# A change to a kernel

A Trainium2 kernel in raw Bass. Each change is traced through the code before it is run; then its result is given, and at the end why.

## The inputs

From the reference program:

~~~python
kernel_name = 'mk_prb_d2_jaxref_r8_84cf0d'
~~~

The reference program's inputs, by name, type and shape:

~~~text
L0_attn_x: float32 [8, 256, 128]
L0_attn_Wq: float32 [128, 128]
L0_attn_Wk: float32 [128, 128]
L0_attn_Wv: float32 [128, 128]
L0_attn_Wo: float32 [128, 128]
L0_attn_bo: float32 [128]
L0_attn_planes_T: float32 [8, 32]
L0_attn_protos_T: float32 [4, 16]
L0_attn_logit_temp: float32 []
L0_ffn_router_w: float32 [128, 8]
L0_ffn_router_b: float32 [8]
L0_ffn_w1: float32 [8, 128, 1024]
L0_ffn_b1: float32 [8, 1024]
L0_ffn_w2: float32 [8, 512, 128]
L0_ffn_b2: float32 [8, 128]
L1_attn_W_q: float32 [128, 128]
L1_attn_W_k: float32 [128, 128]
L1_attn_W_v: float32 [128, 128]
L1_attn_W_b: float32 [128, 4]
L1_attn_conv_w_q: float32 [128, 4]
L1_attn_conv_w_k: float32 [128, 4]
L1_attn_conv_w_v: float32 [128, 4]
L1_attn_fir_short_w: float32 [4, 32, 3]
L1_attn_fir_long_w: float32 [4, 32, 31]
L1_attn_W_fuse1: float32 [512, 256]
L1_attn_b_fuse1: float32 [256]
L1_attn_W_fuse2: float32 [256, 16]
L1_attn_b_fuse2: float32 [16]
L1_attn_others_log_tau: float32 [4]
L1_attn_norm_w: float32 [32]
L1_attn_W_o: float32 [128, 128]
L1_ffn_router_kernel_DE: float32 [128, 8]
L1_ffn_kernel_gating_EDF: float32 [8, 128, 256]
L1_ffn_kernel_up_EDF: float32 [8, 128, 256]
L1_ffn_kernel_down_EFD: float32 [8, 256, 128]
~~~

## The kernel

This version passes the check below. Parts that the changes do not touch are left out, as marked.

~~~python
import numpy as np
import concourse.bass as bass
from concourse import mybir
from contextlib import ExitStack
F32 = mybir.dt.float32
BF16 = mybir.dt.bfloat16
I32 = mybir.dt.int32
ALU = mybir.AluOpType
ACT = mybir.ActivationFunctionType
AX = mybir.AxisListType.X
NT = 16
NB = 8
T = 2048
EPS = 1e-5
NTL = (23, 39)
NPO = 14
ISQ8 = 1.0 / float(np.sqrt(np.float32(8.0)))
class Waits:
    def __init__(self, e):
        self.e = e
        self.past = {}
    def wait_ge(self, event, more=None):
        sem, value = event if more is None else (event, more)
        if value > self.past.get(id(sem), 0):
            self.past[id(sem)] = value
            self.e.wait_ge(sem, value)
    def wait_all(self, events):
        for event in events:
            self.wait_ge(event)
class Count:
    def __init__(self, sem):
        self.sem = sem
        self.n = 0
    def after(self, instruction):
        instruction.then_inc(self.sem, 1)
        self.n += 1
        return (self.sem, self.n)
    @property
    def last(self):
        return (self.sem, self.n)
class Fills:
    def __init__(self, filled, drained):
        self.filled, self.drained = filled, drained
        self.count = [0] * 8
        self.holder = [None] * 8
        self.of, self.before = {}, {}
    def plan(self, step, *banks):
        k = banks[0]
        self.count[k] += 1
        self.of[step] = (k, self.count[k])
        self.before[step] = {self.holder[b]: 0 for b in banks if self.holder[b] is not None}
        for b in banks:
            self.holder[b] = step
    def bank(self, step):
        return self.of[step][0]
    def free(self, step):
        return [self.empty(s) for s in self.before[step]]
    def full(self, step):
        k, n = self.of[step]
        return (self.filled[k], n)
    def empty(self, step):
        k, n = self.of[step]
        return (self.drained[k], n)
def merged(lists):
    order = []
    for k, steps in enumerate(lists):
        for i, s in enumerate(steps):
            order.append(((i + 0.5) / len(steps), k, i, s))
    order.sort(key=lambda x: x[:3])
    return [s for _, _, _, s in order]
def weighted(steps, weight, others):
    total = sum(weight(s) for s in steps)
    res, seen, k = [], 0.0, 0
    for s in steps:
        res.append(s)
        seen += weight(s)
        while k < len(others) and (k + 1) * total <= seen * len(others) + 1e-9 * total:
            res.append(others[k])
            k += 1
    return res + others[k:]
def pipelined(steps, n):
    lags = [lag for _, lag in steps]
    return [(name, m - lag) for m in range(n + max(lags)) for name, lag in steps if 0 <= m - lag < n]
def order_one():
    attn = []
    for m in range(NB + 2):
        a, b, c = m, m - 1, m - 2
        now = []
        if m == 0:
            now += [("proj", 0), ("ds", 0)]
        if c >= 0:
            now += [("sc", c, 0)]
        if a < NB:
            now += [("lmm", a, 0), ("kv", a), ("exp", a, 0)]
        if m == 0:
            now += [("experts", 0)] + [("scatter", n) for n in range(12)]
        if c >= 0:
            now += [("sc", c, 1)]
        if 0 <= b < NB:
            now += [("bucket", b)]
        if c >= 0:
            now += [("mt", c)]
        if a < NB:
            now += [("lmm", a, 1)]
            if a % 2 and a // 2 < 4:
                now += [("q", a // 2, 0), ("q", a // 2, 1)]
            now += [("fin", a, 0)]
        if m == 0:
            now += [("scatter", n) for n in range(12, NT)]
        if 0 <= b < NB:
            now += [("turn", b)]
        if c >= 0:
            now += [("pair", c, 0)]
        if c == NB - 1:
            now += [("rt", 1, 0)]
        if a < NB:
            now += [("exp", a, 1)]
        if a + 1 < NB:
            now += [("proj", a + 1)]
        if c >= 0:
            now += [("pair", c, 1), ("av", c, 0), ("half", c, 0)]
        if a < NB:
            now += [("fin", a, 1)]
        if c >= 0:
            now += [("av", c, 1), ("half", c, 1), ("norm", c)]
        attn += now
    at = attn.index(("lmm", 0, 1))
    attn[at:at] = [("bias", c) for c in range(3)]
    ffn = pipelined((("g0", 2), ("h0", 1), ("t0", 2), ("x0", 0), ("y0", 2)), NTL[0])
    lo, hi = attn.index(("lmm", 1, 0)), int(len(attn) * 0.88)
    one = attn[:lo] + merged([attn[lo:hi], ffn]) + [("weights1",)]
    nback, nln, rest = 0, 0, attn[hi:]
    for i, s in enumerate(rest):
        if s == ("norm", NB - 1):
            one += [("back0", n) for n in range(nback, NT)]
            nback = NT
        one.append(s)
        want = int((NT - 2) * min(1.0, (i + 1) / (0.6 * len(rest))))
        while nback < want and ("norm", nback // 2) in one:
            one.append(("back0", nback))
            nback += 1
        while nln < 4 and nback >= 4 * nln + 4 and ("norm", 2 * nln + 1) in one and (nln < 3 or s == ("norm", NB - 1)):
            one.append(("ln1", nln))
            nln += 1
    assert nback == NT and nln == 4 and one.index(("ln1", 2)) < one.index(("rt", 1, 0))
    return one + [("rt", 1, 1)]
class Pool:
    def __init__(self, units):
        self.units = {u: -1 for u in units}
    def take(self, at, until, n):
        order = sorted(self.units, key=lambda u: (max(self.units[u], -1), u))[:n]
        assert all(self.units[u] < at for u in order), (at, self.units)
        for u in order:
            self.units[u] = until
        return order
def order_two():
    A = []
# ... lines 158 to 170 left out
    fin = [[("fin", u, c) for c in range(2)] for u in range(2)]
    for m, at in enumerate((16, 31, 36)):
        a = A.index(rec[at]) + 1
        A[a:a + 11] = merged([A[a:a + 11], gs[m] + (fin[0] if m == 1 else [])])
    last = gs[3] + fin[1]
    def spread(lo, hi, steps):
        a, b = A.index(lo) + 1, A.index(hi)
        A[a:b] = merged([A[a:b], steps])
# ... lines 179 to 181 left out
    ffn = pipelined((("y1", 4), ("g1", 2), ("t1", 3), ("h1", 1), ("x1", 0)), NTL[1])
    lo, hi = A.index(("kb",)) + 1, A.index(rec[27])
# ... lines 184 to 191 left out
    at = {s: i for i, s in enumerate(one)}
    wide, single = Pool([(0, 1), (2, 3), (4, 5)]), Pool([(6,), (7,)])
    def small(step, s):
        psum.plan(step, *single.take(at[s], at[s], 1)[0])
# ... lines 196 to 200 left out
        elif s[0] in ("lmm", "sc", "pair"):
# ... lines 202 to 207 left out
        elif s[0] in ("kv", "q", "bucket", "turn", "mt", "av", "half", "h0"):
# ... lines 209 to 217 left out
        elif s[0] in ("ln1", "ds"):
# ... lines 219 to 229 left out
        elif s[0] in ("pj", "gr", "hid", "lg", "fin", "h1"):
            psum.plan(s, ring % 3)
            ring += 1
        elif s[0] in ("bi", "bo", "r1") or (s[0] == "r0" and s[1]):
# ... lines 234 to 244 left out
        elif s[0] in ("t1", "y1"):
            psum.plan(s, psum.bank(("g1", s[1])))
def build(nc, io, out):
    ctx = ExitStack()
    with ctx:
        def sem(name):
            return ctx.enter_context(nc.semaphore(name))
        def sb(name, shape, dt=F32):
            return ctx.enter_context(nc.sbuf_tensor(name, shape, dt))
        ONE, TWO = order_one(), order_two()
        ps = ctx.enter_context(nc.psum_tensor("ps", [128, 4096], F32))
        psum = Fills([sem(f"filled{i}") for i in range(8)], [sem(f"drained{i}") for i in range(8)])
        plan_banks(psum, ONE, TWO)
        def bank(step):
            return ps[:, 512 * psum.bank(step):512 * psum.bank(step) + 512]
        def unit(step):
            return ps[:, 512 * psum.bank(step):512 * psum.bank(step) + 1024]
        def s_full(step):
            return psum.filled[psum.bank(step)]
        def s_empty(step):
            return psum.drained[psum.bank(step)]
        X = sb("X", [128, NT, 128])
        XT = sb("XT", [128, T])
        ident = sb("ident", [128, 128])
        cst = sb("cst", [128, 512])
        mask8, maskGL = cst[:, 0:16], cst[:, 16:80]
        wdesc, jio, rm, thr, low = cst[:, 80:88], cst[:, 88:128], cst[:, 128:256], cst[:, 260:276], cst[:, 276:277]
        onesb = sb("onesb", [128, 128], BF16)
        UTb = sb("UTb", [128, 128], BF16)
        OHb = sb("OHb", [128, 128], BF16)
        ohT = sb("ohT", [24, 40], BF16)
        small = sb("small", [128, 1900])
        KV1 = sb("KV1", [128, 768])
        BIGN = 45526
        BIG = sb("BIG", [128, BIGN])
        cursor, scur = [0], [0]
        def take(n):
            a = cursor[0]
            cursor[0] += n
            assert cursor[0] <= BIGN, cursor
            return BIG[:, a:a + n]
        def tiny(n):
            a = scur[0]
            scur[0] += n
            assert scur[0] <= 1900
            return small[:, a:a + n]
# ... lines 291 to 301 left out
        SS = [take(512) for _ in range(2)]
        ST = [take(512) for _ in range(2)]
        XS = [take(128) for _ in range(4)]
        XsT = [take(128) for _ in range(2)]
        YS = [take(128) for _ in range(3)]
        ZR = take(512)
        GA = [ZR[:, 128 * k:128 * k + 128] for k in range(4)]
# ... lines 309 to 314 left out
        bo_b, rw = take(128), take(8)
        b12w = take(1152)
        b12f = b12w[0:24, :]
        b12 = take(576)[0:24, :].bitcast(BF16)
        bpart = take(192)[0:24, :].bitcast(BF16)
        QT = take(2 * T).rearrange("p (u t) -> p u t", u=2)
        KV = take(NT * 256).rearrange("p (n c) -> p n c", n=NT)
        TH = take(1024).rearrange("p (g t) -> p g t", g=4)
        P = [take(2048) for _ in range(3)]
# ... lines 324 to 326 left out
        BV = [take(16 * 9 + 24) for _ in range(2)]
        bz = [take(512).rearrange("p (u q s) -> p u q s", u=2, q=2) for _ in range(2)]
        EX = take(4096)
        ET = [EX[:, 1024 * k:1024 * k + 1024] for k in range(4)]
        AT, ATT = b12w[:, 0:256], b12w[:, 256:512]
        Wproj = take(512)
        XN0 = EX[:, 2048:4096].rearrange("p (n d) -> p n d", n=NT)
        cursor[0] = shared
        WGUf, WDNf = take(8 * 512), take(8 * 2 * 128)
        WGU = WGUf.rearrange("p (e n) -> p e n", e=8)
        WDN = WDNf.rearrange("p (e j n) -> p e j n", e=8, j=2)
        VP = take(8 * 286).rearrange("p (b t) -> p b t", b=8)
        Vh = take(2048)
        VBh = take(2048)
        XN1 = VBh.rearrange("p (n d) -> p n d", n=NT)
        KQT = take(4096)
        KNh = take(2048)
        LT = take(2048)
        TT = take(2048)
        early = cursor[0]
        take(8240)
        FS, FL, DEL = take(2048), take(2048), take(2048)
        cursor[0] = early
        ACC = take(2048)
        PT = [take(1024) for _ in range(4)]
        cursor[0] = early
        PRE = [take(8 * 259).rearrange("p (b t) -> p b t", b=8) for _ in range(2)]
        Y = take(2048)
        TMP = take(2048)
        cursor[0] = early
        DELf = take(2048)
        HID = take(4096).rearrange("p (m t) -> p m t", m=2)
# ... lines 359 to 362 left out
        FSh, FLh = kbT, qnT
        st6 = tiny(96).rearrange("p (n k) -> p n k", n=NT)
        mv = tiny(32).rearrange("p (n k) -> p n k", n=NT)
        rs, isc, mhalf = tiny(16), tiny(2), tiny(64)
        lg, oh, oh2, oh1, ex8 = (tiny(128).rearrange("p (n e) -> p n e", n=NT) for _ in range(5))
        l2 = oh
        mx8, m8b, m2 = tiny(16), tiny(16), tiny(16)
        pos, posi, exi, exf = tiny(32), tiny(32).bitcast(I32), tiny(40).bitcast(I32), tiny(40)
        MX = [tiny(64) for _ in range(2)]
# ... lines 372 to 375 left out
        ssq, rn, be, upd = tiny(64), tiny(64), tiny(64), tiny(64)
        S = KV1[:, 0:256].rearrange("p (b k) -> p b k", b=8)
        Rr = KV1[:, 256:512].rearrange("p (b k) -> p b k", b=8)
        Ur = KV1[:, 512:768].rearrange("p (b k) -> p b k", b=8)
        def v3(a):
            return a.rearrange("p (c k) -> p c k", k=32)
        def c4(a):
            return a.rearrange("p (b n k) -> p b n k", b=8, n=8)
        def fv(a):
            return a.rearrange("p (b t) -> p b t", b=8)
        def b4(a):
            return a.rearrange("p (b k) -> p b k", b=4)
        def bc_last(ap, n):
            return ap.rearrange("p (n o) -> p n o", o=1).to_broadcast([128, ap.shape[1], n])
        def bc_mid(ap, n):
            return ap.rearrange("p (o e) -> p o e", o=1).to_broadcast([128, n, ap.shape[1]])
        def last4(ap, n):
            return ap.rearrange("p b (n o) -> p b n o", o=1).to_broadcast([128, 8, 2, n])
        def part(a, m):
            return fv(a)[:, :, 64 * m:64 * m + 64]
        def part4(a, m):
            return c4(a)[:, :, 2 * m:2 * m + 2, :]
# ... lines 398 to 403 left out
        outf = out.rearrange("(n p) d -> p n d", p=128)
        def gate_views(m):
            lv = LGv[:, :, 2 * m:2 * m + 2, :]
            return lv, lv[:, :, :, 0:3], [lv[:, :, :, 8 + k] for k in range(4)]
        def blocks(i, w):
            v = DEL[:, 32 * i:32 * i + 1]
            return bass.AP(v.tensor, v.offset, [list(v.ap[0]), [528, 2], [1024, 2], [1, w]])
# ... lines 411 to 414 left out
        ZERO_ALL = [16 * 6, 16 * 10]
        d_scat = [sem(f"d_scatter{i}") for i in range(2)]
        SCAT_ALL = [16 * 16, 16 * 32]
# ... lines 418 to 422 left out
        def ys_stored(n):
            return [(d_ys[k], 16 * ((n - k + 2) // 3)) for k in range(3)]
        pool_made, pb_ready = sem("pool_made"), sem("pb_ready")
        ZERO, ONES, UT, BV1, WQP0, WQP, MPAD0 = 1, 3, 4, 6, 7, 8, 9
        moments_ready, rstd_ready, xn_ready = sem("moments_ready"), sem("rstd_ready"), sem("xn_ready")
        isc_ready = sem("isc_ready")
        oh_ready, pos_ready, ex_ready = sem("oh_ready"), sem("pos_ready"), sem("ex_ready")
# ... lines 430 to 436 left out
        heads_ready, sq_ready, ssq_ready, rnorm_ready, norm_ready = (sem(n) for n in ("heads_ready", "sq_ready", "ssq_ready", "rnorm_ready", "norm_ready"))
# ... lines 438 to 442 left out
        skip_done, sum_ready, square_ready, var_ready, rms_ready, ot_ready = (sem(n) for n in ("skip_done", "sum_ready", "square_ready", "var_ready", "rms_ready", "ot_ready"))
        steps_v, tanh1_ready = sem("steps_v"), sem("tanh1_ready")
        block = ctx.enter_context(nc.Block())
        @block.sync
        def _(e):
# ... lines 448 to 451 left out
            def clear(L):
                rows = XSd[L].rearrange("(n p) d -> p n d", p=128)
                w.wait_ge(pool_made, ZERO)
                for n in range(0, NTL[L], 4):
                    k = min(4, NTL[L] - n)
                    e.dma_start(rows[:, n:n + k, :], ZR[:, 0:128 * k].rearrange("p (n d) -> p n d", n=k)).then_inc(d_zero[L], 16)
# ... lines 458 to 476 left out
            def fetch(L, j):
                J = j + NTL[0] * L
                w.wait_ge(d_scat[L], SCAT_ALL[L])
                if J >= 4:
                    w.wait_ge(psum.full(("h0", J - 4) if J - 4 < NTL[0] else ("h1", J - 4 - NTL[0])))
                e.dma_start(XS[J % 4], XSd[L][128 * j:128 * j + 128, :]).then_inc(d_xs[J % 4], 16)
            def store(L, j):
                J = j + NTL[0] * L
                w.wait_ge(psum.empty(("y1" if L else "y0", j)))
                e.dma_start(YSd[L][128 * j:128 * j + 128, :], YS[J % 3]).then_inc(d_ys[J % 3], 16)
# ... lines 487 to 508 left out
        def _(e):
            w = Waits(e)
            reg = {}
            def layernorm(name, c, base):
                step = (name, c)
                for j in range(4):
                    w.wait_ge(xn_ready, base + 4 * c + j + 1)
                    if j == 0:
                        w.wait_ge(d_c, C_ALL)
                        w.wait_all(psum.free(step))
                    src = (XN1 if base else XN0)[:, 4 * c + j, :]
                    t = e.transpose(bank(step)[:, 128 * j:128 * j + 128], src, ident[:, :])
                t.then_inc(s_full(step), 1)
            def router(L, weights, name, chunks):
                step = ("rt", L)
                for c in chunks:
                    if c == 0:
                        w.wait_all(psum.free(step))
                    w.wait_ge(psum.empty((name, c)))
                    for i in range(4 * c, 4 * c + 4):
                        t = e.matmul(bank(step)[:, 8 * i:8 * i + 8], XT[:, 128 * i:128 * i + 128], weights, start=True, stop=True)
                if c == 3:
                    t.then_inc(s_full(step), 1)
            def dispatch(L):
                step = ("ds", L)
                w.wait_ge(pool_made, UT)
                w.wait_all(psum.free(step))
                w.wait_ge(oh_ready, L + 1)
                e.matmul(bank(step)[:, 0:128], UTb[:, :], OHb[:, :], start=True, stop=True)
                e.matmul(bank(step)[:, 128:256], onesb[:, :], OHb[:, :], start=True, stop=True).then_inc(s_full(step), 1)
# ... lines 539 to 547 left out
            def sorted_in(step, J):
                w.wait_ge(d_xs[J % 4], 16 * (J // 4 + 1))
                w.wait_all(psum.free(step))
                e.transpose(bank(step)[:, 0:128], XS[J % 4], ident[:, :]).then_inc(s_full(step), 1)
            for s in ONE:
# ... lines 553 to 660 left out
                elif k == "norm":
                    b = s[1]
                    w.wait_ge(psum.empty(("half", b, 1)))
                    w.wait_all(psum.free(s))
                    for i in range(2):
# ... lines 666 to 675 left out
                elif k == "g0":
                    j = s[1]
                    w.wait_ge(ex_ready, 1)
                    w.wait_ge(d_w1, W1_ALL)
                    w.wait_ge(bias_ready, 3)
                    w.wait_ge(psum.empty(("h0", j)))
                    reg[j] = e.value_load(exi[0:1, j:j + 1], min_val=0, max_val=7)
                    for step, o in ((("f0a", j), 0), (("f0g", j), 512)):
                        w.wait_all(psum.free(step))
                        e.matmul(bank(step)[:, :], XsT[j % 2], W1[:, bass.ds(reg[j] * 1024 + o, 512)], start=True, stop=False)
                        e.matmul(bank(step)[:, :], ohT[:, j:j + 1].to_broadcast([24, 128]), b12[:, o:o + 512],
                                 start=False, stop=True).then_inc(s_full(step), 1)
                elif k == "t0":
                    j = s[1]
# ... lines 690 to 694 left out
                elif k == "y0":
# ... lines 696 to 698 left out
                    for i in range(4):
                        e.matmul(bank(s)[:, 0:128], ST[j % 2][:, 128 * i:128 * i + 128], W2r[:, bass.ds(reg[j] * 512 + 128 * i, 128)],
                                 start=(i == 0), stop=False)
                    e.matmul(bank(s)[:, 0:128], ohT[:, j:j + 1].to_broadcast([24, 128]), b12[:, 1024:1152],
                             start=False, stop=True).then_inc(s_full(s), 1)
                elif k == "ds":
                    dispatch(0)
# ... lines 706 to 710 left out
            def products(step, u, parts, n):
                for b in range(4):
                    for h in range(4):
                        r = slice(32 * h, 32 * h + 32)
                        for k, (lhs, rhs) in enumerate(parts):
                            t = e.matmul(bank(step)[r, 32 * b:32 * b + 32], c4(lhs)[r, 4 * u + b, n, :], rhs[r, 4 * u + b, :],
                                         start=(k == 0), stop=(k == len(parts) - 1))
                t.then_inc(s_full(step), 1)
            for s in TWO:
# ... lines 720 to 812 left out
                elif k == "g1":
# ... lines 814 to 818 left out
                    reg[j] = e.value_load(exi[0:1, j:j + 1], min_val=0, max_val=7)
                    e.matmul(bank(s)[:, :], XsT[(NTL[0] + j) % 2], WGUf[:, bass.ds(reg[j] * 512, 512)], start=True, stop=True).then_inc(s_full(s), 1)
                elif k == "t1":
                    j = s[1]
# ... lines 823 to 834 left out
        def _(e):
# ... lines 836 to 838 left out
            def settle():
                w.wait_ge(own.last)
            def to_heads(dst, src):
                return e.transpose(dst, src)
            def normalise(XN, c, k):
                for i in range(4 * c, 4 * c + 4):
                    own.after(e.bn_stats(st6[:, i, :], X[:, i, :]))
                    settle()
                    own.after(e.bn_aggr(mv[:, i, :], st6[:, i, :]))
                settle()
                e.tensor_scalar(rs[:, 4 * c:4 * c + 4], mv[:, 4 * c:4 * c + 4, 1], EPS, None, ALU.add).then_inc(moments_ready, 1)
                w.wait_ge(rstd_ready, k + c + 1)
                for i in range(4 * c, 4 * c + 4):
                    e.tensor_scalar(XN[:, i, :], X[:, i, :], mv[:, i, 0:1], rs[:, i:i + 1], ALU.subtract, ALU.mult).then_inc(xn_ready, 1)
            def first_max(src, m, dst):
                own.after(e.tensor_reduce(m, src, AX, ALU.max))
                settle()
                own.after(e.tensor_tensor(dst, src, bc_last(m, 8), ALU.is_equal))
                settle()
                own.after(e.tensor_tensor(dst, dst, bc_mid(wdesc, NT), ALU.mult))
                settle()
                own.after(e.tensor_reduce(m8b, dst, AX, ALU.max))
                settle()
                own.after(e.tensor_tensor(dst, dst, bc_last(m8b, 8), ALU.is_equal))
                settle()
            def count(L, masks):
                OHe = KV1[:, 0:128]
                if L == 0:
                    own.after(e.tensor_copy(en(OHe), masks[0]))
                else:
                    own.after(e.tensor_tensor(en(OHe), masks[0], masks[1], ALU.add))
                settle()
                e.tensor_copy(OHb[:, :], OHe).then_inc(oh_ready, 1)
            def dispatch(L, masks):
                OHe, INC, G, CM = KV1[:, 0:128], KV1[:, 128:256], KV1[:, 256:384], KV1[:, 384:768]
                te, end = exf[:, 0:8], exf[:, 8:16]
                step = ("ds", L)
                w.wait_ge(psum.full(step))
                own.after(e.tensor_tensor_scan(INC, rm, bank(step)[:, 128:256], 0.0, ALU.mult, ALU.add))
                settle()
                own.after(e.tensor_tensor(G, INC, bank(step)[:, 128:256], ALU.subtract))
                settle()
                e.tensor_tensor(G, G, bank(step)[:, 0:128], ALU.add).then_inc(s_empty(step), 1)
                own.after(e.tensor_tensor(e3(CM[:, 0:128]), e3(INC)[:, :, 15:16].to_broadcast([128, 8, 16]), bc_mid(thr, 8), ALU.is_gt))
                settle()
                own.after(e.tensor_reduce(te, e3(CM[:, 0:128]), AX, ALU.add))
                settle()
                own.after(e.tensor_tensor_scan(end, rm[:, 1:9], te, 0.0, ALU.mult, ALU.add))
                settle()
                own.after(e.tensor_tensor(te, end, te, ALU.subtract))
                settle()
                w.wait_ge(psum.empty(step))
                own.after(e.scalar_tensor_tensor(e3(G), bc_last(te, 16), 128.0, e3(G), ALU.mult, ALU.add))
                settle()
                v = CM[:, 0:128].rearrange("p (n e) -> p n e", e=8)
                for k, m in enumerate(masks):
                    own.after(e.tensor_tensor(v, en(G), m, ALU.mult))
                    settle()
                    own.after(e.tensor_reduce(pos[:, 16 * k:16 * k + 16], v, AX, ALU.add))
                    settle()
                e.tensor_copy(posi[:, 0:16 * len(masks)], pos[:, 0:16 * len(masks)]).then_inc(pos_ready, 1)
            def experts(L):
                ntl = NTL[L]
                CM, end = KV1[:, 384:768], exf[:, 8:16]
                v = CM[:, 0:8 * ntl].rearrange("p (j e) -> p j e", e=8)
                own.after(e.tensor_tensor(v, bc_mid(end, ntl), bc_last(jio[:, 0:ntl], 8), ALU.is_le))
                settle()
                own.after(e.tensor_reduce(exf[:, 0:ntl], v, AX, ALU.add))
                settle()
                own.after(e.tensor_scalar(exf[:, 0:ntl], exf[:, 0:ntl], 7.0, None, ALU.min))
                settle()
                e.tensor_copy(exi[:, 0:ntl], exf[:, 0:ntl])
                e.tensor_scalar(ohT[:, 0:ntl], exf[0:24, 0:ntl], cst[0:24, 256:257], None, ALU.is_equal).then_inc(ex_ready, 1)
            for c in range(4):
                w.wait_ge(d_x[c], 16)
                normalise(XN0, c, 0)
            w.wait_ge(isc_ready, 1)
            own.after(e.tensor_scalar(isc[:, 0:1], isc[:, 0:1], 0.01, 20.0, ALU.max, ALU.min))
            settle()
# ... lines 918 to 921 left out
            settle()
            e.tensor_scalar(PBd, PBd, isc[:, 1:2], None, ALU.mult).then_inc(pb_ready, 1)
            w.wait_ge(d_c, C_ALL)
            own.after(e.tensor_reduce(own_rows, mask8.rearrange("p (j q x) -> p q x j", j=4, q=2)[:, :, 0, :], AX, ALU.add))
            e.tensor_reduce(one_row, ident[:, :].rearrange("p (j q c) -> p q c j", j=4, q=2)[:, :, 8, :], AX, ALU.add).then_inc(sel_ready, 1)
            step = ("rt", 0)
            w.wait_ge(psum.full(step))
            e.tensor_tensor(lg, bank(step)[:, 0:128].rearrange("p (n e) -> p n e", n=NT), bc_mid(rb_b, NT), ALU.add).then_inc(s_empty(step), 1)
            w.wait_ge(d_c, C_ALL)
            w.wait_ge(psum.empty(step))
            first_max(lg, mx8, oh)
            count(0, [oh])
            def sorted_out(s, J, cols):
                w.wait_ge(psum.full(s))
                if J >= 3:
                    w.wait_ge(d_ys[J % 3], 16 * (J // 3))
                e.tensor_copy(YS[J % 3], bank(s)[:, cols:cols + 128]).then_inc(s_empty(s), 1)
            def back(idx, n, weight):
                w.wait_ge(d_ga[idx % 4], 16 * (idx // 4 + 1))
                if n in xw:
                    w.wait_ge(xw[n])
                e.scalar_tensor_tensor(X[:, n, :], GA[idx % 4], weight[:, n:n + 1], X[:, n, :], ALU.mult, ALU.add).then_inc(back_done, 1)
                xw[n] = (back_done, idx + 1)
            seen = set()
            for s in ONE:
# ... lines 947 to 1005 left out
                elif k == "half":
                    _, b, u = s
                    w.wait_ge(psum.full(s))
                    if b:
                        w.wait_ge(psum.full(("norm", b - 1)))
                        w.wait_ge(psum.empty(("half", b - 1, u)))
                    v = bank(s).rearrange("p (f i q c) -> p i f q c", f=2, i=2, q=4)
                    zv = zo[:, 16 * u:16 * u + 16].rearrange("p (i f q) -> p i f q", i=2, f=2)
# ... lines 1014 to 1029 left out
                elif k == "bias":
                    c = s[1]
                    x = b12f[:, 384 * c:384 * c + 384]
                    o = b12[:, 384 * c:384 * c + 384]
                    w.wait_ge(d_w1, W1_ALL)
                    if c == 0:
                        w.wait_ge(d_w0, W0_ALL)
# ... lines 1037 to 1063 left out
                elif k == "ln1":
                    c = s[1]
                    for b in (2 * c, 2 * c + 1):
                        w.wait_ge(d_back[b], 32)
                        w.wait_ge(psum.empty(("wo", b)))
                    normalise(XN1, c, 4)
                seen.add(s)
            w.wait_ge(itau_exp, 1)
            own.after(e.reciprocal(itau, itau))
            w.wait_ge(d_w3, W3_ALL)
            own.after(e.tensor_scalar(cw, cw, 0.5, None, ALU.mult))
            e.tensor_scalar(wo1, wo1, nw, None, ALU.mult).then_inc(scaled_ready, 1)
            step = ("rt", 1)
            w.wait_ge(psum.full(step))
            e.tensor_copy(lg, bank(step)[:, 0:128].rearrange("p (n e) -> p n e", n=NT)).then_inc(s_empty(step), 1)
            w.wait_ge(psum.empty(step))
            first_max(lg, mx8, oh1)
# ... lines 1081 to 1086 left out
            for s in TWO:
# ... lines 1088 to 1123 left out
                elif k == "l2":
# ... lines 1125 to 1130 left out
                    for u in range(2):
                        w.wait_ge(sq_ready, 2 * x + u + 1)
                        e.tensor_reduce(ssq[:, 32 * u:32 * u + 32], v3(TMP)[:, 32 * u:32 * u + 32, :], AX, ALU.add).then_inc(ssq_ready, 1)
                    w.wait_ge(ssq_ready, 3 * x + 2)
                    e.tensor_scalar(ssq, ssq, 1e-6, None, ALU.add).then_inc(ssq_ready, 1)
                    w.wait_ge(rnorm_ready, x + 1)
                    w.wait_ge(heads_ready, 2 * x + 2)
                    e.tensor_tensor(v3(dst), v3(dst), bc_last(rn, 32), ALU.mult).then_inc(norm_ready, 1)
                elif k == "vh":
                    w.wait_ge(conv_ready, 2)
# ... lines 1141 to 1305 left out
                elif k == "nm":
# ... lines 1307 to 1311 left out
                    settle()
                    e.tensor_scalar(q1, q1, 1.0 / 32.0, EPS, ALU.mult, ALU.add).then_inc(var_ready, 1)
                    w.wait_ge(rms_ready, m + 1)
                    w.wait_ge(sum_ready, m + 1)
                    own.after(e.tensor_tensor(dl, dl, last4(q1, 32), ALU.mult))
                    settle()
                    to_heads(part(FSh, m), part(DEL, m)).then_inc(ot_ready, 1)
# ... lines 1319 to 1329 left out
                elif k == "g1":
                    j = s[1]
                    J = NTL[0] + j
# ... lines 1333 to 1346 left out
        def _(e):
            w = Waits(e)
            e.dma_start(ident[:, :], io["ident"]).then_inc(d_c, 16)
            e.dma_start(cst[:, 0:408], io["cst"]).then_inc(d_c, 16)
            e.dma_start(misc[:, 0:32], io["misc"]).then_inc(d_wa, 16)
            e.dma_start(rw, io["rw"]).then_inc(d_wa, 16)
# ... lines 1353 to 1356 left out
            e.dma_start(wkv, io["wkv"]).then_inc(d_w0, 16)
            e.dma_start(woT, io["woT"]).then_inc(d_w0, 16)
            e.dma_start(bo_b, io["bo"]).then_inc(d_w0, 16)
            def transposed(step, c):
                w.wait_ge(psum.full(step))
                e.activation(XT[:, 512 * c:512 * c + 512], bank(step)[:, :], ACT.Copy).then_inc(s_empty(step), 1)
            def sorted_in(s, J):
                w.wait_ge(psum.full(s))
                if J >= 2:
                    j = J - 2
                    w.wait_ge(psum.full(("f0g", j) if j < NTL[0] else ("g1", j - NTL[0])))
                e.activation(XsT[J % 2], bank(s)[:, 0:128], ACT.Copy).then_inc(s_empty(s), 1)
            for c in range(4):
                transposed(("ln0", c), c)
            w.wait_ge(d_wa, WA_ALL)
            e.activation(isc[:, 0:1], lt_b, ACT.Exp).then_inc(isc_ready, 1)
            step = ("wp",)
            w.wait_ge(psum.full(step))
# ... lines 1375 to 1450 left out
            for s in TWO:
# ... lines 1452 to 1468 left out
                elif k == "taps":
# ... lines 1470 to 1480 left out
                    if x == 2:
                        w.wait_ge(ssq_ready, 2)
                    for u, h in enumerate(hv):
                        w.wait_ge(taps_ready, 2 * x + u + 1)
# ... lines 1485 to 1489 left out
                        h = slice(1024 * u, 1024 * u + 1024)
                        w.wait_ge(heads_ready, 2 * x + u + 1)
                        e.activation(TMP[:, h], dst[:, h], ACT.Square).then_inc(sq_ready, 1)
                elif k == "firs":
                    w.wait_ge(conv_ready, 2)
                    e.activation(fv(FS), VP[:, :, 28:284], ACT.Copy, scale=fs_w[:, 0:1]).then_inc(fir0_ready, 1)
                    e.activation(fv(FL), VP[:, :, 0:256], ACT.Copy, scale=fl_w[:, 0:1]).then_inc(fir0_ready, 1)
                elif k == "fp":
# ... lines 1498 to 1500 left out
                    if j == 31 - NPO:
                        w.wait_ge(heads_ready, 4)
                        e.activation(fv(ACC)[:, half, :], src, ACT.Copy, scale=fl_w[:, j:j + 1]).then_inc(pt_ready, 1)
                    else:
                        w.wait_ge(acc_done, npt - 3)
# ... lines 1506 to 1524 left out
                elif k == "hid":
                    _, m, j = s
                    w.wait_ge(psum.full(s))
                    e.activation(part(HID[:, j, :], m), fv(bank(s)[:, :]), ACT.Gelu, bias=bf1[:, j:j + 1]).then_inc(s_empty(s), 1)
                elif k == "pr":
                    m = s[1]
# ... lines 1531 to 1534 left out
                    e.activation(p3, p3, ACT.Exp).then_inc(gate_exp, 1)
                elif k == "nm":
                    m = s[1]
                    w.wait_ge(sum_ready, m + 1)
                    e.activation(part4(FLh, m), part4(DEL, m), ACT.Square).then_inc(square_ready, 1)
                elif k == "h1":
                    sorted_in(s, NTL[0] + s[1])
                elif k == "g1":
                    j = s[1]
                    J = NTL[0] + j
# ... lines 1545 to 1548 left out
                elif k == "t1":
                    j = s[1]
                    J = NTL[0] + j
# ... lines 1552 to 1556 left out
        def _(e):
            w = Waits(e)
            e.memset(ZR, 0.0).then_inc(pool_made, 1)
            e.memset(mhalf, -0.5).then_inc(pool_made, 1)
            w.wait_ge(pool_made, 2)
            e.memset(onesb[:, :], 1.0).then_inc(pool_made, 1)
            def rstd(c, k):
                sl = slice(4 * c, 4 * c + 4)
                w.wait_ge(moments_ready, k + c + 1)
                e.tensor_tensor(rs[:, sl], rs[:, sl], mhalf[:, 0:4], ALU.pow).then_inc(rstd_ready, 1)
            for c in range(4):
                rstd(c, 0)
            w.wait_ge(d_c, C_ALL)
            e.tensor_copy(UTb[:, :], cst[:, 280:408]).then_inc(pool_made, 1)
            for s in BV:
                e.memset(s, 1.0).then_inc(pool_made, 1)
            e.memset(WqP, 0.0).then_inc(pool_made, 1)
            w.wait_ge(d_w0, W0_ALL)
            w.wait_ge(pool_made, WQP0)
            e.tensor_copy(WqP.rearrange("p u (h c) -> p (u h) c", c=16)[:, :, 0:8], wqT.rearrange("p (h d) -> p h d", d=8)).then_inc(pool_made, 1)
            w.wait_ge(pb_ready, 1)
            e.memset(PB, 0.0).then_inc(pool_made, 1)
            def scatter(L, k, n, xn):
                e.indirect_dma_start(XSd[L], bass.IndirectOffsetOnAxis(ap=posi[:, 16 * k + n:16 * k + n + 1], axis=0),
                                     xn[:, n, :], None).then_inc(d_scat[L], 16)
            def gather(L, idx, k, n):
                for event in ys_stored(NTL[0] + NTL[1]):
                    w.wait_ge(event)
                w.wait_ge(back_done, idx - 3)
                e.indirect_dma_start(GA[idx % 4], None, YSd[L],
                                     bass.IndirectOffsetOnAxis(ap=posi[:, 16 * k + n:16 * k + n + 1], axis=0)).then_inc(d_ga[idx % 4], 16)
            seen = set()
            for s in ONE:
# ... lines 1590 to 1599 left out
                    w.wait_ge(d_zero[0], ZERO_ALL[0])
                    scatter(0, 0, s[1], XN0)
                elif k == "ln1":
                    rstd(s[1], 4)
                elif k == "back0":
                    n = s[1]
                    for event in ys_stored(NTL[0]):
# ... lines 1607 to 1611 left out
                seen.add(s)
            w.wait_ge(psum.empty(("ln1", 3)))
            for s in PRE:
                e.memset(s[:, :, 0:3], 0.0).then_inc(pad_ready, 1)
            e.memset(VP[:, :, 0:30], 0.0).then_inc(pad_ready, 1)
            na = 0
            for s in TWO:
# ... lines 1619 to 1627 left out
                    a = fv(ACC)[:, 4 * u:4 * u + 4, :]
                    e.tensor_tensor(a, a, PT[na % 4].rearrange("p (b t) -> p b t", b=4), ALU.add).then_inc(acc_done, 1)
                    na += 1
                elif k == "l2":
                    x = 1 - s[1]
                    w.wait_ge(ssq_ready, 3 * x + 3)
                    e.tensor_tensor(rn, ssq, mhalf, ALU.pow).then_inc(rnorm_ready, 1)
                elif k == "nm":
                    q1 = gate_views(s[1])[2][0]
                    w.wait_ge(var_ready, s[1] + 1)
                    e.tensor_tensor(q1, q1, mhalf[:, 0:16].rearrange("p (b n) -> p b n", b=8), ALU.pow).then_inc(rms_ready, 1)
                elif k == "beta":
                    w.wait_ge(beta_ready, 1)
                    w.wait_ge(d_scat[1], SCAT_ALL[1])
# ... lines 1642 to 1648 left out
                elif k == "cb":
# ... lines 1650 to 1652 left out
                    vh = part4(Vh, m)
                    e.tensor_tensor(vh, vh, last4(gate_views(m)[2][3], 32), ALU.mult).then_inc(skip_done, 1)
                elif k == "back1":
                    n, kk = (list(range(0, NT, 2)) + list(range(1, NT, 2)))[s[1] // 2], s[1] % 2
                    gather(1, s[1], kk, n)
def kernel(**inputs):
# ... lines 1659 to 1686 left out
    a["b12"] = _np.tile(_np.concatenate([g["L0_ffn_b1"], g["L0_ffn_b2"]], axis=1), (3, 1))
# ... lines 1688 to 1694 left out
    a["nw"] = _np.tile(g["L1_attn_norm_w"], 4).reshape(128, 1)
# ... lines 1696 to 1724 left out
    for name, v in a.items():
        v = _np.ascontiguousarray(v)
        arrays[f"in_{name}"] = v
        io[name] = nc.dram_tensor(f"in_{name}", v.shape, _mybir.dt.from_np(v.dtype), kind="ExternalInput").ap()
    for name, n in (("xs0", 23), ("ys0", 23), ("xs1", 39), ("ys1", 39)):
        io[name] = nc.dram_tensor(name, (128 * n, 128), _mybir.dt.float32, kind="Internal").ap()
    out = nc.dram_tensor("out_0", (2048, 128), _mybir.dt.float32, kind="ExternalOutput").ap()
# ... lines 1732 to 1735 left out
~~~

## The check

Each version is built for the chip and then run in the instruction-level simulator with its race detector on. The run must end, and the outputs must be finite and agree with the reference within bounds. A version can fail by a data race, a semaphore race, a deadlock, NaN or inf, wrong values, a read of memory that it has not written, or a refusal by the build. The simulator fills memory that was never written with NaN and refuses most reads of bytes that still belong to an earlier tile.

## Change 1, to the kernel above

~~~diff
--- before.py
+++ after.py
@@ -82,68 +82,54 @@
     lags = [lag for _, lag in steps]
     return [(name, m - lag) for m in range(n + max(lags)) for name, lag in steps if 0 <= m - lag < n]
 def order_one():
-    attn = []
-    for m in range(NB + 2):
-        a, b, c = m, m - 1, m - 2
-        now = []
-        if m == 0:
-            now += [("proj", 0), ("ds", 0)]
+    attn = [("proj", 0), ("ds", 0)]
+    for a in range(NB + 1):
+        c = a - 1
+        if a < NB:
+            attn += [("lmm", a, 0), ("kv", a)]
+        if a == 0:
+            attn += [("experts", 0)] + [("scatter", n) for n in range(12)]
         if c >= 0:
-            now += [("sc", c, 0)]
+            attn += [("bucket", c)]
         if a < NB:
-            now += [("lmm", a, 0), ("kv", a), ("exp", a, 0)]
-        if m == 0:
-            now += [("experts", 0)] + [("scatter", n) for n in range(12)]
+            attn += [("exp", a, 0)]
         if c >= 0:
-            now += [("sc", c, 1)]
-        if 0 <= b < NB:
-            now += [("bucket", b)]
+            attn += [("turn", c), ("sc", c, 0)]
+        if a < NB:
+            attn += [("lmm", a, 1)]
+            if a % 2 == 0:
+                attn += [("q", a // 2, 0), ("q", a // 2, 1)]
+        if a == 0:
+            attn += [("bias", 0)]
         if c >= 0:
-            now += [("mt", c)]
+            attn += [("sc", c, 1)]
         if a < NB:
-            now += [("lmm", a, 1)]
-            if a % 2 and a // 2 < 4:
-                now += [("q", a // 2, 0), ("q", a // 2, 1)]
-            now += [("fin", a, 0)]
-        if m == 0:
-            now += [("scatter", n) for n in range(12, NT)]
-        if 0 <= b < NB:
-            now += [("turn", b)]
+            attn += [("exp", a, 1)]
         if c >= 0:
-            now += [("pair", c, 0)]
-        if c == NB - 1:
-            now += [("rt", 1, 0)]
+            attn += [("mt", c)]
         if a < NB:
-            now += [("exp", a, 1)]
+            attn += [("fin", a, 0)]
+        if a == 0:
+            attn += [("scatter", n) for n in range(12, NT)] + [("bias", 1)]
+        if c >= 0:
+            attn += [("pair", c, 0)]
         if a + 1 < NB:
-            now += [("proj", a + 1)]
+            attn += [("proj", a + 1)]
         if c >= 0:
-            now += [("pair", c, 1), ("av", c, 0), ("half", c, 0)]
+            attn += [("pair", c, 1), ("av", c, 0), ("half", c, 0)]
         if a < NB:
-            now += [("fin", a, 1)]
+            attn += [("fin", a, 1)]
+        if a == 0:
+            attn += [("bias", 2)]
         if c >= 0:
-            now += [("av", c, 1), ("half", c, 1), ("norm", c)]
-        attn += now
-    at = attn.index(("lmm", 0, 1))
-    attn[at:at] = [("bias", c) for c in range(3)]
+            attn += [("av", c, 1), ("half", c, 1), ("norm", c)]
     ffn = pipelined((("g0", 2), ("h0", 1), ("t0", 2), ("x0", 0), ("y0", 2)), NTL[0])
-    lo, hi = attn.index(("lmm", 1, 0)), int(len(attn) * 0.88)
-    one = attn[:lo] + merged([attn[lo:hi], ffn]) + [("weights1",)]
-    nback, nln, rest = 0, 0, attn[hi:]
-    for i, s in enumerate(rest):
-        if s == ("norm", NB - 1):
-            one += [("back0", n) for n in range(nback, NT)]
-            nback = NT
-        one.append(s)
-        want = int((NT - 2) * min(1.0, (i + 1) / (0.6 * len(rest))))
-        while nback < want and ("norm", nback // 2) in one:
-            one.append(("back0", nback))
-            nback += 1
-        while nln < 4 and nback >= 4 * nln + 4 and ("norm", 2 * nln + 1) in one and (nln < 3 or s == ("norm", NB - 1)):
-            one.append(("ln1", nln))
-            nln += 1
-    assert nback == NT and nln == 4 and one.index(("ln1", 2)) < one.index(("rt", 1, 0))
-    return one + [("rt", 1, 1)]
+    lo, hi = attn.index(("lmm", 1, 0)) + 1, attn.index(("bucket", NB - 1))
+    last = attn[hi:]
+    k = last.index(("half", NB - 1, 0)) + 1
+    last = last[:k] + [("ln1", c) for c in range(3)] + [("rt", 1, 0)] + last[k:]
+    return (attn[:lo] + merged([attn[lo:hi], ffn]) + [("weights1",)] + [("back0", n) for n in range(NT)] + last
+            + [("ln1", 3), ("rt", 1, 1)])
 class Pool:
     def __init__(self, units):
         self.units = {u: -1 for u in units}
@@ -272,7 +258,7 @@
         onesb = sb("onesb", [128, 128], BF16)
         UTb = sb("UTb", [128, 128], BF16)
         OHb = sb("OHb", [128, 128], BF16)
-        ohT = sb("ohT", [24, 40], BF16)
+        ohT = sb("ohT", [128, 40], BF16)
         small = sb("small", [128, 1900])
         KV1 = sb("KV1", [128, 768])
         BIGN = 45526
@@ -315,7 +301,8 @@
         bo_b, rw = take(128), take(8)
         b12w = take(1152)
         b12f = b12w[0:24, :]
-        b12 = take(576)[0:24, :].bitcast(BF16)
+        b12z = take(576)
+        b12 = b12z.bitcast(BF16)
         bpart = take(192)[0:24, :].bitcast(BF16)
         QT = take(2 * T).rearrange("p (u t) -> p u t", u=2)
         KV = take(NT * 256).rearrange("p (n c) -> p n c", n=NT)
@@ -363,7 +350,7 @@
         FSh, FLh = kbT, qnT
         st6 = tiny(96).rearrange("p (n k) -> p n k", n=NT)
         mv = tiny(32).rearrange("p (n k) -> p n k", n=NT)
-        rs, isc, mhalf = tiny(16), tiny(2), tiny(64)
+        rs, isc, mhalf = tiny(16), tiny(2), tiny(4)
         lg, oh, oh2, oh1, ex8 = (tiny(128).rearrange("p (n e) -> p n e", n=NT) for _ in range(5))
         l2 = oh
         mx8, m8b, m2 = tiny(16), tiny(16), tiny(16)
@@ -423,7 +410,7 @@
         def ys_stored(n):
             return [(d_ys[k], 16 * ((n - k + 2) // 3)) for k in range(3)]
         pool_made, pb_ready = sem("pool_made"), sem("pb_ready")
-        ZERO, ONES, UT, BV1, WQP0, WQP, MPAD0 = 1, 3, 4, 6, 7, 8, 9
+        ZERO, ONES, B120, UT, BV1, WQP0, WQP, MPAD0 = 1, 3, 4, 5, 7, 8, 9, 10
         moments_ready, rstd_ready, xn_ready = sem("moments_ready"), sem("rstd_ready"), sem("xn_ready")
         isc_ready = sem("isc_ready")
         oh_ready, pos_ready, ex_ready = sem("oh_ready"), sem("pos_ready"), sem("ex_ready")
@@ -683,7 +670,7 @@
                     for step, o in ((("f0a", j), 0), (("f0g", j), 512)):
                         w.wait_all(psum.free(step))
                         e.matmul(bank(step)[:, :], XsT[j % 2], W1[:, bass.ds(reg[j] * 1024 + o, 512)], start=True, stop=False)
-                        e.matmul(bank(step)[:, :], ohT[:, j:j + 1].to_broadcast([24, 128]), b12[:, o:o + 512],
+                        e.matmul(bank(step)[:, :], ohT[:, j:j + 1].to_broadcast([128, 128]), b12[:, o:o + 512],
                                  start=False, stop=True).then_inc(s_full(step), 1)
                 elif k == "t0":
                     j = s[1]
@@ -699,7 +686,7 @@
                     for i in range(4):
                         e.matmul(bank(s)[:, 0:128], ST[j % 2][:, 128 * i:128 * i + 128], W2r[:, bass.ds(reg[j] * 512 + 128 * i, 128)],
                                  start=(i == 0), stop=False)
-                    e.matmul(bank(s)[:, 0:128], ohT[:, j:j + 1].to_broadcast([24, 128]), b12[:, 1024:1152],
+                    e.matmul(bank(s)[:, 0:128], ohT[:, j:j + 1].to_broadcast([128, 128]), b12[:, 1024:1152],
                              start=False, stop=True).then_inc(s_full(s), 1)
                 elif k == "ds":
                     dispatch(0)
@@ -840,14 +827,15 @@
                 w.wait_ge(own.last)
             def to_heads(dst, src):
                 return e.transpose(dst, src)
-            def normalise(XN, c, k):
+            def moments(c):
                 for i in range(4 * c, 4 * c + 4):
-                    own.after(e.bn_stats(st6[:, i, :], X[:, i, :]))
-                    settle()
+                    st = own.after(e.bn_stats(st6[:, i, :], X[:, i, :]))
+                w.wait_ge(st)
+                for i in range(4 * c, 4 * c + 4):
                     own.after(e.bn_aggr(mv[:, i, :], st6[:, i, :]))
                 settle()
                 e.tensor_scalar(rs[:, 4 * c:4 * c + 4], mv[:, 4 * c:4 * c + 4, 1], EPS, None, ALU.add).then_inc(moments_ready, 1)
-                w.wait_ge(rstd_ready, k + c + 1)
+            def normalise(XN, c):
                 for i in range(4 * c, 4 * c + 4):
                     e.tensor_scalar(XN[:, i, :], X[:, i, :], mv[:, i, 0:1], rs[:, i:i + 1], ALU.subtract, ALU.mult).then_inc(xn_ready, 1)
             def first_max(src, m, dst):
@@ -908,10 +896,15 @@
                 own.after(e.tensor_scalar(exf[:, 0:ntl], exf[:, 0:ntl], 7.0, None, ALU.min))
                 settle()
                 e.tensor_copy(exi[:, 0:ntl], exf[:, 0:ntl])
-                e.tensor_scalar(ohT[:, 0:ntl], exf[0:24, 0:ntl], cst[0:24, 256:257], None, ALU.is_equal).then_inc(ex_ready, 1)
+                e.tensor_scalar(ohT[:, 0:ntl], exf[:, 0:ntl], cst[:, 256:257], None, ALU.is_equal).then_inc(ex_ready, 1)
             for c in range(4):
                 w.wait_ge(d_x[c], 16)
-                normalise(XN0, c, 0)
+                moments(c)
+            for c in range(4):
+                w.wait_ge(rstd_ready, c + 1)
+                own.after(e.reciprocal(rs[:, 4 * c:4 * c + 4], rs[:, 4 * c:4 * c + 4]))
+                settle()
+                normalise(XN0, c)
             w.wait_ge(isc_ready, 1)
             own.after(e.tensor_scalar(isc[:, 0:1], isc[:, 0:1], 0.01, 20.0, ALU.max, ALU.min))
             settle()
@@ -1030,7 +1023,8 @@
                 elif k == "bias":
                     c = s[1]
                     x = b12f[:, 384 * c:384 * c + 384]
-                    o = b12[:, 384 * c:384 * c + 384]
+                    o = b12[0:24, 384 * c:384 * c + 384]
+                    w.wait_ge(pool_made, B120)
                     w.wait_ge(d_w1, W1_ALL)
                     if c == 0:
                         w.wait_ge(d_w0, W0_ALL)
@@ -1066,7 +1060,9 @@
                     for b in (2 * c, 2 * c + 1):
                         w.wait_ge(d_back[b], 32)
                         w.wait_ge(psum.empty(("wo", b)))
-                    normalise(XN1, c, 4)
+                    moments(c)
+                    w.wait_ge(rstd_ready, 4 + c + 1)
+                    normalise(XN1, c)
                 seen.add(s)
             w.wait_ge(itau_exp, 1)
             own.after(e.reciprocal(itau, itau))
@@ -1134,6 +1130,8 @@
                     w.wait_ge(ssq_ready, 3 * x + 2)
                     e.tensor_scalar(ssq, ssq, 1e-6, None, ALU.add).then_inc(ssq_ready, 1)
                     w.wait_ge(rnorm_ready, x + 1)
+                    own.after(e.reciprocal(rn, rn))
+                    settle()
                     w.wait_ge(heads_ready, 2 * x + 2)
                     e.tensor_tensor(v3(dst), v3(dst), bc_last(rn, 32), ALU.mult).then_inc(norm_ready, 1)
                 elif k == "vh":
@@ -1312,6 +1310,8 @@
                     settle()
                     e.tensor_scalar(q1, q1, 1.0 / 32.0, EPS, ALU.mult, ALU.add).then_inc(var_ready, 1)
                     w.wait_ge(rms_ready, m + 1)
+                    own.after(e.reciprocal(q1, q1))
+                    settle()
                     w.wait_ge(sum_ready, m + 1)
                     own.after(e.tensor_tensor(dl, dl, last4(q1, 32), ALU.mult))
                     settle()
@@ -1357,6 +1357,10 @@
             e.dma_start(wkv, io["wkv"]).then_inc(d_w0, 16)
             e.dma_start(woT, io["woT"]).then_inc(d_w0, 16)
             e.dma_start(bo_b, io["bo"]).then_inc(d_w0, 16)
+            for c in range(4):
+                sl = slice(4 * c, 4 * c + 4)
+                w.wait_ge(moments_ready, c + 1)
+                e.activation(rs[:, sl], rs[:, sl], ACT.Sqrt).then_inc(rstd_ready, 1)
             def transposed(step, c):
                 w.wait_ge(psum.full(step))
                 e.activation(XT[:, 512 * c:512 * c + 512], bank(step)[:, :], ACT.Copy).then_inc(s_empty(step), 1)
@@ -1490,6 +1494,8 @@
                         h = slice(1024 * u, 1024 * u + 1024)
                         w.wait_ge(heads_ready, 2 * x + u + 1)
                         e.activation(TMP[:, h], dst[:, h], ACT.Square).then_inc(sq_ready, 1)
+                    w.wait_ge(ssq_ready, 3 * x + 3)
+                    e.activation(rn, ssq, ACT.Sqrt).then_inc(rnorm_ready, 1)
                 elif k == "firs":
                     w.wait_ge(conv_ready, 2)
                     e.activation(fv(FS), VP[:, :, 28:284], ACT.Copy, scale=fs_w[:, 0:1]).then_inc(fir0_ready, 1)
@@ -1535,8 +1541,11 @@
                     e.activation(p3, p3, ACT.Exp).then_inc(gate_exp, 1)
                 elif k == "nm":
                     m = s[1]
+                    q1 = gate_views(m)[2][0]
                     w.wait_ge(sum_ready, m + 1)
                     e.activation(part4(FLh, m), part4(DEL, m), ACT.Square).then_inc(square_ready, 1)
+                    w.wait_ge(var_ready, m + 1)
+                    e.activation(q1, q1, ACT.Sqrt).then_inc(rms_ready, 1)
                 elif k == "h1":
                     sorted_in(s, NTL[0] + s[1])
                 elif k == "g1":
@@ -1558,14 +1567,8 @@
             w = Waits(e)
             e.memset(ZR, 0.0).then_inc(pool_made, 1)
             e.memset(mhalf, -0.5).then_inc(pool_made, 1)
-            w.wait_ge(pool_made, 2)
             e.memset(onesb[:, :], 1.0).then_inc(pool_made, 1)
-            def rstd(c, k):
-                sl = slice(4 * c, 4 * c + 4)
-                w.wait_ge(moments_ready, k + c + 1)
-                e.tensor_tensor(rs[:, sl], rs[:, sl], mhalf[:, 0:4], ALU.pow).then_inc(rstd_ready, 1)
-            for c in range(4):
-                rstd(c, 0)
+            e.memset(b12z, 0.0).then_inc(pool_made, 1)
             w.wait_ge(d_c, C_ALL)
             e.tensor_copy(UTb[:, :], cst[:, 280:408]).then_inc(pool_made, 1)
             for s in BV:
@@ -1600,7 +1603,10 @@
                     w.wait_ge(d_zero[0], ZERO_ALL[0])
                     scatter(0, 0, s[1], XN0)
                 elif k == "ln1":
-                    rstd(s[1], 4)
+                    sl = slice(4 * s[1], 4 * s[1] + 4)
+                    w.wait_ge(pool_made, 2)
+                    w.wait_ge(moments_ready, 4 + s[1] + 1)
+                    e.tensor_tensor(rs[:, sl], rs[:, sl], mhalf, ALU.pow).then_inc(rstd_ready, 1)
                 elif k == "back0":
                     n = s[1]
                     for event in ys_stored(NTL[0]):
@@ -1628,14 +1634,6 @@
                     a = fv(ACC)[:, 4 * u:4 * u + 4, :]
                     e.tensor_tensor(a, a, PT[na % 4].rearrange("p (b t) -> p b t", b=4), ALU.add).then_inc(acc_done, 1)
                     na += 1
-                elif k == "l2":
-                    x = 1 - s[1]
-                    w.wait_ge(ssq_ready, 3 * x + 3)
-                    e.tensor_tensor(rn, ssq, mhalf, ALU.pow).then_inc(rnorm_ready, 1)
-                elif k == "nm":
-                    q1 = gate_views(s[1])[2][0]
-                    w.wait_ge(var_ready, s[1] + 1)
-                    e.tensor_tensor(q1, q1, mhalf[:, 0:16].rearrange("p (b n) -> p b n", b=8), ALU.pow).then_inc(rms_ready, 1)
                 elif k == "beta":
                     w.wait_ge(beta_ready, 1)
                     w.wait_ge(d_scat[1], SCAT_ALL[1])
~~~

### Trace

1. Hunks in order.
 - `order_one`: three-stage attention order becomes two-stage (`c = a - 1`); `q` moves to even `a`, the three `bias` steps spread out, and all `back0` precede the last batch.
 - `ohT` grows to 128 rows; `b12` becomes all 128 rows of `b12z`.
 - `mhalf` shrinks from 64 to 4 columns.
 - `B120` enters the `pool_made` numbering.
 - Both bias matmuls use K = 128.
 - `normalise` splits into `moments` and `normalise`; layer 0 uses Sqrt on ACT plus a VectorE reciprocal.
 - `experts` writes 128 rows of `ohT`.
 - `bias` waits `B120`; `ln1` is split.
 - `l2` and `nm`: pow on GpSimd becomes Sqrt on ACT plus reciprocal.
 - GpSimd loses `rstd`, `l2` and `nm`, and gains a memset of `b12z`.

2. `pool_made` count. GpSimd increments in program order: `ZR` 1, `mhalf` 2, `onesb` 3, `b12z` 4, `UTb` 5, two `BV` 6 and 7, `WqP` memset 8, `WqP` copy 9, `PB` 10. The constants are `ZERO, ONES, B120, UT, BV1, WQP0, WQP, MPAD0 = 1, 3, 4, 5, 7, 8, 9, 10`. All agree. The Trainium skill's architecture page gives each engine its own instruction stream, and every increment here comes from GpSimd. The removed wait on 2 guarded only the pow reading `mhalf`, and `ln1` now carries `w.wait_ge(pool_made, 2)`.

3. Can the K = 128 bias matmul read unwritten rows? `b12` rows 24 to 127 come from `e.memset(b12z, 0.0)`: 576 fp32 words, or 1152 bf16, all columns. `bias` waits `B120` before writing rows 0 to 23. `g0` waits `bias_ready` 3, which follows that wait on VectorE, so PE is ordered after the memset too. `y0` follows `g0` on PE.

4. Other operand: `ohT[:, 0:ntl]` takes `exf[:, 0:ntl]` and `cst[:, 256:257]`. `te` and `end` are full-height views, and `e.dma_start(cst[:, 0:408], ...)` loads all partitions of column 256. Rows above 23 hold 0 or 1 and multiply zeros. `g0` waits `ex_ready`. The sum is unchanged and finite.

5. Space: `b12z` takes the same 576 words as before, so BIG offsets stay; `small` loses 60 columns; `ohT` is 80 bytes a partition in either version, since rows add nothing to the free size.

6. Layer-0 statistics. `moments(0)`: four `bn_stats`, wait on the last, four `bn_aggr`, settle, add into `rs`, `moments_ready` 1. VectorE runs on to 4. ACT waits c+1 and increments `rstd_ready` 1..4 in order. VectorE waits c+1, takes the reciprocal in place, settles, then normalises; `mv` was settled. ACT's `ident` and `cst` loads are issued before it blocks, so no cycle forms. The lines loading `X` (with `d_x`) are not printed.

7. `rstd_ready` now has two producers. GpSimd's first increment waits `moments_ready` 5, which VectorE issues only after waiting `rstd_ready` 4. So values 1..4 are ACT's and 5..8 GpSimd's, with order fixed. `ln1` uses pow directly, without a reciprocal, which is correct there; `mhalf` is [128, 4], matching `rs[:, sl]`.

8. `l2`. VectorE increments `ssq_ready` for two reduces and one add, so 3x+3 is the finished sum. ACT's two Squares feed the reduces before ACT waits 3x+3. VectorE reaches its reduces without needing later ACT work on the printed lines. Then Sqrt, `rnorm_ready` x+1, reciprocal, settle, multiply.
 - Second trip: VectorE overwrites `ssq` after waiting `rnorm_ready` 1, so ACT's read is finished. ACT overwrites `rn` after `ssq_ready` 6, emitted by VectorE after the first multiply.
 - Lines 1485–1489, which open the block holding this code and bind its `x`, are left out.

9. `nm`. ACT: Square, then wait `var_ready` m+1, Sqrt on `q1`, `rms_ready`. VectorE emits `var_ready` from the squares, waits `rms_ready`, then reciprocal, settle, multiply. `q1` is defined in ACT's branch and `gate_views` is in `build`'s scope. `sum_ready` is waited on before the Square as before, so ACT does not block ahead of its own producer.

10. Removed GpSimd branches take away waits on `ssq_ready` and `var_ready`. Did a later GpSimd write lean on them? The `ACC` add belongs to the branch behind `pt_ready`/`acc_done`, whose starting lines are partly hidden; ACT's first `ACC` write still waits `heads_ready` 4. `cb` has its waits in lines 1650–1652, not printed. `gather` waits on its own `ys_stored` and `back_done`. No printed access loses its order.

11. `order_one`, first trip a = 0: proj 0, ds, lmm 0 0, kv 0, experts, 12 scatters, exp, lmm 0 1, q 0, bias 0, exp 0 1, fin 0 0, four scatters, bias 1, proj 1, fin 0 1, bias 2. The FFN merge begins only after `("lmm", 1, 0)`, so scatters, `experts` and all three `bias` steps precede `g0` 0. `AT`/`ATT` reuse `b12w`; batch 0's bucket, turn and sc start at a = 1, after bias 2 in the list, though the writer's line is hidden.

12. Middle trip a = 3, c = 2: bucket 2, turn 2, sc 2 need fin 2 (a = 2) and q 1 (a = 2). For a = 4, c = 3 also uses q 1. Each dependency lies earlier in the list. `half` waits `("norm", b - 1)`, which ended the previous iteration.

13. Last trip a = 8: `last` is bucket 7 to norm 7, with ln1 0..2 and rt 1 0 put after half 7 0. All `back0` stand before it, so 12 and 13 follow norm 6, while 14 and 15 precede norm 7; the old loop also forced all `back0` before norm 7. ln1 0..2 wait batches 0..5, whose norms are earlier. ln1 3 follows norm 7 and precedes rt 1 1. No cycle appears between `d_back` and `wo`.

14. Does `XN1` overlay live attention data? It aliases `VBh` in the shared region. The old order interleaved ln1 0..2 among the attention tail as soon as four rows were back; now they come after half 7 0 behind all `back0`. That is no fresh conflict on the printed lines.

15. Banks. `Pool.take` asserts that units are free, with lifetimes in `plan_banks`, partly hidden. In the new order lmm(a,0) and exp(a,0) come before sc(c,0), and lmm(a,1) and exp(a,1) before pair(c,0). `free`, `full` and `empty` are derived from the order, so waits follow the new plan.

16. Weighing. The riskiest new access is PE reading `b12` rows 24 to 127, closed by `w.wait_ge(pool_made, B120)` ahead of `bias_ready` 3. Remaining doubt sits in hidden bank lifetimes and buffer waits under the new order. The forecast is that the version should pass.

Verdict before the run: it passes the check (chance of passing: 76 in 100).

### Result

The version passed the check.

## Why change 1 passed

A near version failed with a data race:

~~~text
RaceCondition: Single-core race (core 0)
READ(BIG) without proper synchronization with prior op WRITE(BIG) which is DVE instruction #845, but this READ is only synchronized with DVE instructions through #844.
Prior Instruction I-8735 : DVE Reciprocal wait:S[rms_ready]>=1 out=[dt.float32@BIG_set+35702:[[45526, 128], [256, 8], [32, 2]]] in=[dt.float32@BIG_set+35702:[[45526, 128], [256, 8], [32, 2]]]  update:S[steps_v]++1
[cut]
~~~

From that version to this one:

~~~diff
--- before.py
+++ after.py
@@ -1312,4 +1312,5 @@
                     w.wait_ge(rms_ready, m + 1)
                     own.after(e.reciprocal(q1, q1))
+                    settle()
                     w.wait_ge(sum_ready, m + 1)
                     own.after(e.tensor_tensor(dl, dl, last4(q1, 32), ALU.mult))
~~~

The place where the near version broke was VectorE's `nm` step. Before the change, `q1` was finished by GpSimd's `ALU.pow`, and `w.wait_ge(rms_ready, m + 1)` ordered VectorE's multiply after it. Now `rms_ready` comes from ACT's Sqrt, and the last writer of `q1` is VectorE's own `own.after(e.reciprocal(q1, q1))`. The multiply `e.tensor_tensor(dl, dl, last4(q1, 32), ALU.mult)` reads those bytes.

The added `settle()` is `w.wait_ge(own.last)`, a wait on the reciprocal's own increment. The near version differs only in lacking that line. Its message names the write: DVE Reciprocal #845, waiting `S[rms_ready]>=1`, in place on BIG with pattern [256, 8], [32, 2], which is `q1` in trip m = 0. The reader, synchronized only through #844, is cut off; likely it is the multiply. The `sum_ready` wait left there did not cover #845.

The rule, from the message and the Trainium skill's VectorE page, is that program order on VectorE does not make a read after write safe. The other new reciprocals, on `rs` and `rn`, have their own `settle()`.

On a chip. No chip run of this version is shown, and a pass in the simulator leaves that open.

The trace in hindsight. The forecast was right. Step 9 decided it: "waits `rms_ready`, then reciprocal, settle, multiply" is the chain that the near version breaks. The step lists the settle without saying that it alone orders the multiply, and step 16 ranks `b12` as riskiest instead.

Step 5 is false in "`small` loses 60 columns": `small` stays [128, 1900]; only the `tiny` cursor advances 60 less (64 to 4).

Steps 12 and 15 rested on left-out lines for `sc`'s use of `q` and for bank lifetimes; steps 10, 11 and 14 also met hidden waits or writers. The pass settles these doubts for the simulator's check only.

To carry over. When the last write of an operand moves from another engine onto VectorE, check that a wait or an explicit drain on VectorE covers that new write before the VectorE reader; the old cross-engine wait now covers only the step before it.
